# A change to a kernel

A Trainium2 kernel in Tile. Each change is traced through the code before it is run; then its result is given, and at the end why.

## The inputs

From the reference program:

~~~python
kernel_name = 'mk_gnn_preln_d1_gnn_r8_ca77dd'
_drawn_inputs = setup_inputs
def setup_inputs(seed: int=0):
    np.random.seed(seed)
    _w = jnp.asarray
    def _rec_inputs():
        import jax
        import jax.numpy as jnp
        _gk = jax.random.key(seed)
        x = -0.000202 + 1 * jax.random.normal(jax.random.fold_in(_gk, 1), (6250, 128), jnp.float32)
        src = jax.random.randint(jax.random.fold_in(_gk, 2), (200000,), 0, 6250, jnp.int32)
        dst = jnp.minimum((6250 * jax.random.uniform(jax.random.fold_in(_gk, 3), (200000,)) ** 2.0).astype(jnp.int32), 49999)
        _o = jnp.argsort(dst, stable=True)
        src = src[_o]
        dst = dst[_o]
        edge_attr_20 = jax.random.uniform(jax.random.fold_in(_gk, 11), (200000, 20), jnp.float32, 0.0, 1)
        edge_weight1 = jax.random.uniform(jax.random.fold_in(_gk, 13), (200000, 1), jnp.float32, 0.0, 1)
        return (x, src, dst, edge_attr_20, edge_weight1)
    x, src, dst, edge_attr_20, edge_weight1 = _rec_inputs()
    def _L0_gnn_setup():
        import jax, jax.numpy as jnp
        import numpy as np
        N_ATOMS = 6250
        N_PAIRS = 200000
        F = 128
        NF = 128
        RBF = 20
        LOG2 = float(np.log(2.0))
        def shifted_softplus(x):
            return jax.nn.softplus(x) - LOG2
        key = jax.random.key(seed)
        ks = jax.random.split(key, 12)
        inv = lambda n: 1.0 / np.sqrt(n)
        return {'atomic_embedding': jax.random.normal(ks[0], (N_ATOMS, F), jnp.float32), 'pair_indices': jax.random.randint(ks[1], (2, N_PAIRS), 0, N_ATOMS, jnp.int32), 'f_ij': jax.random.uniform(ks[2], (N_PAIRS, RBF), jnp.float32), 'f_ij_cutoff': jax.random.uniform(ks[3], (N_PAIRS, 1), jnp.float32), 'W_in': jax.random.normal(ks[4], (F, NF), jnp.float32) * inv(F), 'W_f1': jax.random.normal(ks[5], (RBF, NF), jnp.float32) * inv(RBF), 'b_f1': jnp.zeros((NF,), jnp.float32), 'W_f2': jax.random.normal(ks[6], (NF, NF), jnp.float32) * inv(NF), 'b_f2': jnp.zeros((NF,), jnp.float32), 'W_o1': jax.random.normal(ks[7], (NF, F), jnp.float32) * inv(NF), 'b_o1': jnp.zeros((F,), jnp.float32), 'W_o2': jax.random.normal(ks[8], (F, F), jnp.float32) * inv(F), 'b_o2': jnp.zeros((F,), jnp.float32)}
    _L0_gnn_all = _L0_gnn_setup()
    _L0_gnn_in = {k: v for k, v in _L0_gnn_all.items() if k in ('W_in', 'W_f1', 'b_f1', 'W_f2', 'b_f2', 'W_o1', 'b_o1', 'W_o2', 'b_o2')}
    del _L0_gnn_all
    return {'x': x, 'src': src, 'dst': dst, 'edge_attr_20': edge_attr_20, 'edge_weight1': edge_weight1, 'L0_gnn_W_in': _L0_gnn_in['W_in'], 'L0_gnn_W_f1': _L0_gnn_in['W_f1'], 'L0_gnn_b_f1': _L0_gnn_in['b_f1'], 'L0_gnn_W_f2': _L0_gnn_in['W_f2'], 'L0_gnn_b_f2': _L0_gnn_in['b_f2'], 'L0_gnn_W_o1': _L0_gnn_in['W_o1'], 'L0_gnn_b_o1': _L0_gnn_in['b_o1'], 'L0_gnn_W_o2': _L0_gnn_in['W_o2'], 'L0_gnn_b_o2': _L0_gnn_in['b_o2']}
def setup_inputs(seed=0):
    import zlib
    import numpy as np
    out = dict(_drawn_inputs(seed))
    spreads = {'L0_gnn_b_f1': (0.0, 0.1),
     'L0_gnn_b_f2': (0.0, 0.1),
     'L0_gnn_b_o1': (0.0, 0.1),
     'L0_gnn_b_o2': (0.0, 0.1)}
    factors = {}
    for name, (base, spread) in spreads.items():
        noise = np.random.default_rng([zlib.crc32(name.encode()), seed]).standard_normal(out[name].shape)
        drawn = base * np.exp(spread * noise) if base else spread * noise
        out[name] = jnp.asarray(drawn.astype(out[name].dtype))
    for name, factor in factors.items():
        out[name] = (out[name] * factor).astype(out[name].dtype)
    return out
~~~

## The kernel

This version passes the check below. Parts that the changes do not touch are left out, as marked.

~~~python
from contextlib import ExitStack
import concourse.bass as bass
import concourse.tile as tile
from concourse import mybir
from concourse._compat import with_exitstack
F32 = mybir.dt.float32
BF16 = mybir.dt.bfloat16
I32 = mybir.dt.int32
I16 = mybir.dt.int16
F16 = mybir.dt.float16
AF = mybir.ActivationFunctionType
ALU = mybir.AluOpType
AX = mybir.AxisListType
PSUM = bass.MemoryType.PSUM
DRAM = bass.MemoryType.DRAM
SP = mybir.EngineType.SP
EPS = 1e-5
P = 128
SC = 1024
SEG = 512
GRP = 16
CAP = 32
BCAP = 16
OVC = 128
SLOTS = GRP * BCAP + OVC
MP0 = 2
MPGAPS = (2,)
MPEND = 1
RND = 8
RLAST = 2
RKQ = 8
ULAG = 7
AT = {
    "pm": (1, "D2"), "rem1": (2, "DM"), "rem2": (2, "DR"), "ext": (2, "AX"), "p0": (3, "PE2"), "p1": (3, "PE2"),
    "p2": (4, "PE1"), "p3": (4, "PE1"), "o0": (4, "A0"), "o1": (4, "A0"), "o2": (5, "L"), "o3": (5, "A0"), "rg0": (4, "A1"), "rg1": (5, "A1"),
    "over_pe": (1, "PE1"), "over_out": (1, "PE1"), "over_idx": (5, "DM"), "over_dg": (6, "L"), "over_row": (6, "PE2"),
    "over_eq": (1, "D0"), "over_sum": (8, "PE2"), "over_copy": (1, "A0"), "over_ji": (2, "DM"), "over_int": (3, "AX"),
# ... lines 38 to 44 stand in the diff
    "l_ji": (1, "DM"), "l_int": (4, "L"),
}
UCLASS = 0
LSHIFT = 0
MAGIC = 12582912.0
BIG = 1024
SW = 16
LEARLY = 12
LLAG = 12
LASTLAG = 5
LCAP = 7
# ... lines 56 to 62 stand in the diff
HB = 64
NR = 3 * WIN
NACC = 4
# ... lines 66 to 72 stand in the diff
             wo2, consts, ident, cmap, out, n_edges):
    nc = tc.nc
    N = out.shape[0]
    NP = x.shape[0]
    NB, RB, BE = fB.shape
    EP = NB * BE
    KF = 6 * RB
    K1 = KF + 3
    FE = RB * BE // P
    NSC = EP // SC
    HALF = NSC // 2
    spread = big(NSC)
    NCH = -(-n_edges // P)
    NQ = -(-NCH // 4)
    NPT = NP // P
    groups = node_groups(NP)
    tgroups = [(g * 512, min(4, (NP - g * 512) // P)) for g in range(-(-NP // 512))]
    NG = len(groups)
    caps = base_caps(NP, NSC)
    ACC_R = NP + P
    GN = NP // GRP
    ZR = 10 if ACC_R % 10 == 0 else 1
    ZEARLY = 3
    K1_END, K2_END, K3_END = 0, 16, 100
    Z2, Z3 = range(ZR), range(14, 14 + 3 * ZR, 3)
    mpq = sorted_quads(NQ)
    mpi = {q: n for n, q in enumerate(mpq)}
    rounds = unit_rounds(mpq)
    uslots = unit_slots(rounds)
    units = {i for us in uslots for i in us}
    mbufs = [max(len(qs) + sum(q > qs[-1] and q + 4 <= us[2 * j + 1] for q in mpq) for qs, us in zip(rounds, uslots))
             for j in range(2)]
    splain = [q for q in range(NQ) if q not in mpi]
    plain = {q: n for n, q in enumerate(splain)}
    NS = len(splain)
    SR = -(-NS // 2)
    LB, LE = listed(NS) if spread else (0, 0)
    CE = min(128, EP // P) if spread else EP // P
    CB = min(4 * NS + 64, EP // P) if spread else 0
# ... lines 112 to 127 left out
    cp = ctx.enter_context(tc.tile_pool(name="cp", bufs=1))
# ... lines 129 to 131 left out
    ld = edge.enter_context(tc.tile_pool(name="ld", bufs=3))
    wk = edge.enter_context(tc.tile_pool(name="wk", bufs=2))
    sp_ = edge.enter_context(tc.tile_pool(name="sp", bufs=4))
    ps = edge.enter_context(tc.tile_pool(name="ps", bufs=2, space=PSUM))
# ... lines 136 to 145 left out
    fmax = cp.tile([P, NB], F32, name="fmax")
# ... lines 147 to 149 left out
    fst = {}
# ... lines 151 to 230 left out
    def prep_norm(g):
# ... lines 232 to 238 left out
        xn = wk.tile([P, 2, P], F32, tag="rm", name="xn", bufs=1)
        for t in range(T):
            nc.vector.tensor_scalar(xn[:, t], pst["x", g][:, t], pst[g]["mv"][:, t, 0:1], rs[:, t:t + 1],
                                    op0=ALU.subtract, op1=ALU.mult)
# ... lines 243 to 251 left out
        h = wk.tile([P, 2, P], F32, tag="h", name="h", bufs=1)
        nc.scalar.activation(h[:, :T], pst[g]["hps"][:, :T], AF.Relu)
        pst[g]["h"] = h
    def prep_mm(g):
        T = groups[g][1]
        xps = ps.tile([P, 4, P], F32, tag="B", name="xps", bufs=4)
        for t in range(T):
            nc.tensor.matmul(xps[:, t, :], pst[g]["h"][:, t, :], win_sb, start=True, stop=True)
        pst[g]["xs"] = xps
    def prep_x1(g):
        T = groups[g][1]
        x3 = wk.tile([P, 2, 3, P], BF16, tag="x3", name="x3", bufs=1)
        nc.scalar.copy(x3[:, :T, 0], pst[g]["xs"][:, :T])
        pst[g]["x3"] = x3
    def prep_rm(g):
        T = groups[g][1]
        rm = wk.tile([P, 2, P], F32, tag="rm", name="rm", bufs=1)
        nc.vector.tensor_tensor(rm[:, :T], pst[g]["xs"][:, :T], pst[g]["x3"][:, :T, 0], op=ALU.subtract)
        pst[g]["rm"] = rm
    def prep_x2(g):
        T = groups[g][1]
        nc.scalar.copy(pst[g]["x3"][:, :T, 1], pst[g]["rm"][:, :T])
    def prep_x3(g):
        o, T = groups[g]
        w = T * P
        x3 = pst[g]["x3"]
        nc.vector.tensor_tensor(x3[:, :T, 2], pst[g]["rm"][:, :T], x3[:, :T, 1], op=ALU.subtract)
        tab_write(g)
    def tab_write(g):
        o, T = groups[g]
        nc.sync.dma_start(tab[o * 3:(o + T * P) * 3, :].rearrange("(p t k) f -> p t k f", t=T, k=3),
                          pst[g]["x3"][:, :T])
        del pst[g]
    def fb_load(b):
        t_ = ld.tile([P, FE], F32, tag="fb", name="fb", bufs=2)
        nc.sync.dma_start(t_, fB[b].rearrange("r e -> (r e)").rearrange("(p e) -> p e", p=P))
        fst[b] = {"f": t_}
# ... lines 289 to 308 stand in the diff
        pp, hh, nh = s % HALF, s // HALF, min(SC, NQ * SEG - s * SC) // SEG
        top = caps[s]
        u = s % 2
        if u == 0:
            late["rb"] = ld.tile([P, 2, SEG], BF16, tag="rb", name="rb", bufs=2)
        rb, ft = late["rb"], fts[s // 2 % len(fts)]
        if s < 2 or u == 0:
            c = 1 if s < 2 else 2
            n = min(c * SC, NQ * SEG - s * SC)
            b, o = s * SC // BE, s * SC % BE
            for g, m in FPARTS:
                nc.sync.dma_start(ft[g * RB:(g + m) * RB, u * SC:u * SC + n],
                                  fsd[b, :m].rearrange("g (r e) -> (g r) e", r=RB)[:, o:o + n])
            for j in range(2):
                nc.sync.dma_start(rb[j * HB:(j + 1) * HB, u:u + c], reld[s:s + c, j * SEG:(j + 1) * SEG].unsqueeze(0)
                                  .to_broadcast([HB, c, SEG]))
        wn = ld.tile([P, 2, P], BF16, tag="wn", name="wn")
        m = SEG // seg_of(s)
        _, regs = nc.values_load_multi_w_load_instructions(
            base_3[pp:pp + 1, hh, 0:m * nh], engines=[SP], min_val=0, max_val=3 * top,
            skip_runtime_bounds_check_because="three times a place clamped on the chip to [0, top]")
        for k in range(m * nh):
            j, c = divmod(k, m)
            nc.sync.dma_start(wn[j * HB:j * HB + NR, c, :], tab[bass.ds(regs[k], NR), :])
        loads[s] = (ft[:, u * SC:(u + 1) * SC], rb[:, u], wn)
    def s1_pe(q):
        ft = loads[q // 2][0]
        j = q % 2
        z = ps.tile([P, 512], F32, tag="A", name="z", bufs=4)
        nc.tensor.matmul(z, ws, ft[:K1, j * SEG:(j + 1) * SEG], start=True, stop=True)
        st.setdefault(q, {})["z"] = z
    def s1_exp(q):
        a = wk.tile([P, 512], F32, tag="e", name="a", bufs=3)
        nc.scalar.activation(a, st[q]["z"], AF.Exp)
        st[q]["a"] = a
    def s1_ln(q):
        a = st[q]["a"]
        nc.scalar.activation(a, a, AF.Ln, bias=half, scale=0.5)
    def s1_oh(q):
        if q % 2 == 0:
            rb = loads[q // 2][1]
            oh = wk.tile([P, 512], BF16, tag="oh", name="oh")
            v = slice(0, min(2, NQ - q) * HB)
            nc.vector.tensor_scalar(oh[v], rb[v], rowid[v], None, op0=ALU.is_equal)
            late["oh"] = oh
        st[q]["oh"] = late["oh"]
    sbs = {}
    def sb_load(k):
        n = min(2, NS - 2 * k) * SEG
        t_ = ld.tile([P, 2 * SEG], I16, tag="sb", name="sb", bufs=4)
        nc.sync.dma_start(t_[:, :n], src16[k:k + 1, :n].to_broadcast([P, n]))
        sbs[k] = t_
    def plainq(q):
        return q not in mpi and not LB <= plain[q] < LE
    def s1_eq(q):
        if not plainq(q):
            return
        n = plain[q]
# ... lines 367 to 373 stand in the diff
                                    v[:, 2 * b * P:2 * (b + 1) * P].rearrange("p (i t) -> p t i", t=2),
                                    srcT_sb[:, n * 4 + 2 * b:n * 4 + 2 * b + 2].unsqueeze(2).to_broadcast([P, 2, P]),
                                    op=ALU.is_equal)
        st[q]["eq"] = eq
    lst = {}
    def l_base(w):
        return ACC_R + P * (NW - 1 - w)
    def l_eq(k):
        n = 2 * k
        eq = wk.tile([P, 4, P, 2], BF16, tag="eql", name="eql", bufs=2)
        nc.vector.tensor_tensor(eq, sbs.pop(k).rearrange("p (b i t) -> p b i t", b=4, t=2),
                                srcT_sb[:, n * 4:n * 4 + 8].rearrange("p (b t) -> p b t", t=2).unsqueeze(2)
                                .to_broadcast([P, 4, P, 2]), op=ALU.is_equal)
        lst["eq", k] = eq
    def l_count(g):
        t = ps.tile([P, 512], F32, tag="B", name="lcnt", bufs=4)
        for k in range(2):
            eq = lst.pop(("eq", 2 * g + k))
            for c in range(8):
                nc.tensor.matmul(t[:, 8 * k + c:8 * k + c + 1], eq[:, c // 2, :, c % 2], wgtb, start=True, stop=True)
        lst["cnt", g] = t
    def l_dup(w, g):
        if g == 0:
            lst["dup", w] = sp_.tile([P, 4 * SW], F32, tag="ldup", name="ldup", bufs=2)
        gg = (LB + SW * w) // 4 + g
        nc.vector.tensor_scalar(lst["dup", w][:, 16 * g:16 * g + 16], lst.pop(("cnt", gg))[:, :16], wgt2, None,
                                op0=ALU.is_ge)
    def l_scan(w):
        n = 4 * wsize[w]
        dup = lst["dup", w][:, :n]
        j = sp_.tile([P, 4 * SW], F32, tag="lj", name="lj", bufs=1)[:, :n]
        nc.vector.tensor_tensor_scan(j, dup, dup, 0.0, op0=ALU.add, op1=ALU.max)
        jd = sp_.tile([P, 4 * SW], BF16, tag="ljd", name="ljd", bufs=1)[:, :n]
        nc.vector.tensor_tensor(jd, j, dup, op=ALU.mult)
        tot = sp_.tile([P, 1], BF16, tag="ltot", name="ltot", bufs=1)
        nc.vector.tensor_copy(tot, j[:, n - 1:])
        lst["j", w], lst["jd", w], lst["tot", w] = j, jd, tot
    def l_before(w):
        t = ps.tile([P, 512], F32, tag="B", name="lpre", bufs=4)
        nc.tensor.matmul(t[:, 0:1], tri, lst.pop(("tot", w)), start=True, stop=True)
        lst["pre", w] = t
    def l_index(w):
        n0 = 4 * (LB + SW * w)
        n = 4 * wsize[w]
        dup, j, pre = lst.pop(("dup", w))[:, :n], lst.pop(("j", w)), lst.pop(("pre", w))[:, 0:1]
# ... lines 419 to 423 left out
        nc.vector.tensor_scalar(bad, row, float(P), None, op0=ALU.is_gt)
        nc.vector.scalar_tensor_tensor(bad, j, float(LCAP), bad, op0=ALU.is_gt, op1=ALU.max)
        nc.vector.tensor_scalar(row, row, float(l_base(w) - 1), None, op0=ALU.add)
        nc.vector.scalar_tensor_tensor(j, row, trash, bad, op0=ALU.subtract, op1=ALU.mult)
        nc.vector.tensor_tensor(row, row, j, op=ALU.subtract)
# ... lines 429 to 433 left out
    def l_id(w):
        n0 = 4 * (LB + SW * w)
        jd = lst.pop(("jd", w))
# ... lines 437 to 444 left out
        nc.vector.tensor_tensor(two[:, :, 1], own, two[:, :, 0], op=ALU.subtract)
        lst["two", w] = two
    def l_place(w):
        t = ps.tile([P, 512], F32, tag="B", name="lid", bufs=4)
        oh, two = lst.pop(("oh", w)), lst.pop(("two", w))
# ... lines 450 to 453 left out
    def l_take(w):
        nc.vector.tensor_reduce(idl[:, w:w + 1], lst.pop(("lid", w))[:, 0:2], axis=AX.X, op=ALU.add)
# ... lines 456 to 461 left out
    def l_start(j):
        mp["L", j] = {"so": idl[:, j:j + 1]}
    def l_dg(j):
        dg = wk.tile([P, P], F32, tag="ldg", name="ldg", bufs=1)
        nc.scalar.mul(dg, idt, idl[:, j:j + 1])
        mp["L", j]["dg"] = dg
    def l_same(j):
        eq = wk.tile([P, P], F32, tag="leq", name="leq", bufs=1)
        nc.vector.tensor_scalar(eq, mp["L", j].pop("row")[:, :P], idl[:, j:j + 1], None, op0=ALU.is_equal)
        mp["L", j]["eq"] = eq
    def l_sum(j):
        t = ps.tile([P, 512], F32, tag="B", name="lsum", bufs=4)
        for k in range(NACC):
            nc.tensor.matmul(t[:, :P], mp["L", j]["eq"], lst["m", j][:, k], start=(k == 0), stop=(k == NACC - 1))
        nc.tensor.matmul(t[:, P:P + 1], mp["L", j]["eq"], wgt, start=True, stop=True)
        mp["L", j]["sum"] = t
    def l_copy(j):
        s = sp_.tile([P, 132], F32, tag="os", name="os", bufs=6)
        nc.scalar.copy(s[:, :P + 1], mp["L", j].pop("sum")[:, :P + 1])
        mp["L", j]["os"] = s
    def l_ji(j):
        jd = sp_.tile([P, 2], F32, tag="ojd", name="ojd", bufs=5)
        nc.vector.tensor_scalar(jd[:, 0:1], idl[:, j:j + 1], trash, None, op0=ALU.subtract)
        nc.vector.scalar_tensor_tensor(jd[:, 1:2], mp["L", j]["os"][:, P:P + 1], wgt2, jd[:, 0:1], op0=ALU.is_lt,
                                       op1=ALU.mult)
        mp["L", j]["jd"] = jd
# ... lines 488 to 492 left out
        xg = ps.tile([P, 4, P], F32, tag="A", name="xg", bufs=4)
        W = ps.tile([P, 4, P], F32, tag="A", name="W", bufs=4)
# ... lines 495 to 506 left out
    def s2_copy(q):
        xc = wk.tile([P, 4, P], F32, tag="xc", name="xc")
        for c in range(4):
            nc.scalar.mul(xc[:, c, :], st[q]["xg"][:, c, :], late["c", q // CQ][:, 4 * (q % CQ) + c:4 * (q % CQ) + c + 1])
# ... lines 511 to 520 left out
    def s3_pe(q):
# ... lines 522 to 525 left out
        for h in range(2):
            pp = ps.tile([P, 2, 256], F32, tag="B", name="pp", bufs=4)
            for c in range(2):
                k = 2 * h + c
                nc.tensor.matmul(pp[:, c, :129], st[q]["eq"][:, k, :], m[:, k, :129], start=True, stop=True)
            st[q]["p"].append(pp)
    def s3_copy(q, h):
# ... lines 533 to 536 left out
        nc.scalar.copy(st[q]["s"][:, 2 * h:2 * h + 2, :129], st[q]["p"][h][:, :, :129])
    def s3_idx(q):
# ... lines 539 to 543 left out
        if late.get("jg") != g:
            late["jg"] = g
            late["jd"] = sp_.tile([P, 16], F32, tag="jd", name="jd", bufs=2)
            n16 = min(16, 4 * NS - 16 * g)
            nc.vector.tensor_scalar(late["jd"][:, :n16], srcT_sb[:, 16 * g:16 * g + n16], trash, None,
                                    op0=ALU.subtract)
        k = 4 * (plain[q] % 4)
        jd = late["jd"][:, k:k + 4]
# ... lines 552 to 570 left out
    def scatter(s, ji, rows=ACC_R):
        k = acc_of(sc_n[0])
        sc_n[0] += 1
        nc.gpsimd.indirect_dma_start(out=accs[k][:rows, :], out_offset=bass.IndirectOffsetOnAxis(ap=ji, axis=0), in_=s,
                                     in_offset=None, compute_op=ALU.add)
    rk = {}
    mp = {}
    def rank_group(r):
# ... lines 579 to 582 left out
        nc.vector.tensor_scalar(srcf[:, :nc4], srcT_sb[:, o:o + nc4], float(GN // 2), None, op0=ALU.subtract)
# ... lines 584 to 586 left out
        nc.vector.tensor_scalar(cnt, cnt, MAGIC, MAGIC, op0=ALU.add, op1=ALU.subtract)
# ... lines 588 to 592 left out
    def rank_local(r):
# ... lines 594 to 597 left out
        nc.scalar.copy(ext[:, :nc4, 2], rk[r]["cnt"])
# ... lines 599 to 619 left out
    def rank_own(r):
        n = rk[r]["n"]
        rank = wk.tile([P, 4 * RKQ], F32, tag="rank", name="rank", bufs=1)[:, :n]
        nc.vector.tensor_reduce(rank, rk[r]["ps"][:, :n * GRP].rearrange("p (x g) -> p x g", g=GRP), axis=AX.X,
# ... lines 624 to 631 left out
    def rank_slot(r):
# ... lines 633 to 639 left out
        nc.vector.scalar_tensor_tensor(tn, po, float(BIG + GRP * BCAP), a, op0=ALU.add, op1=ALU.subtract)
        nc.vector.tensor_tensor(tn, tn, ov, op=ALU.mult)
        nc.vector.tensor_tensor(a, a, tn, op=ALU.add)
        nc.vector.scalar_tensor_tensor(tn, po, float(OVC), ov, op0=ALU.is_ge, op1=ALU.mult)
        pos = wk.tile([P, 4 * RKQ], F32, tag="pos", name="pos")
        nc.vector.scalar_tensor_tensor(pos[:, :n], tn, 4096.0, a, op0=ALU.mult, op1=ALU.add)
        o = 4 * (NS + RKQ * r)
        nc.vector.tensor_copy(dropT[:, o:o + n], tn)
        rk[r] = {"pos": pos, "ext": rk[r]["ext"]}
    def perm_oh(q):
        r, j = divmod(mpi[q], RKQ)
        pm = pg.tile([P, 4, SLOTS], BF16, tag="pm", name="pm")
        for c in range(4):
            nc.vector.tensor_scalar(pm[:, c], iotp, rk[r]["pos"][:, 4 * j + c:4 * j + c + 1], None,
                                    op0=ALU.is_equal)
        mp.setdefault(q, {})["pm"] = pm
    def high(t):
        return t.bitcast(BF16)[:, :, 1::2]
    def part_new(q):
        mp.setdefault(q, {})["pt"] = pg.tile([P, 4, MW], F32, tag="pt", name="pt")
        return mp[q]["pt"]
    def part_rem(q, k):
        pt = mp[q]["pt"]
        a = pt[:, :, (k - 1) * P:k * P]
        nc.vector.tensor_tensor(pt[:, :, k * P:(k + 1) * P], a, high(a), op=ALU.subtract)
        if k == 2:
            del st[q]
    def part_ext(q):
        r, j = divmod(mpi[q], RKQ)
        nc.scalar.copy(mp[q]["pt"][:, :, 3 * P:MW], rk[r]["ext"][:, 4 * j:4 * j + 4])
    def permute(q, k):
        h, s = divmod(k, 2)
        t = ps.tile([P, 512], F32, tag="B", name="pq", bufs=4)
        for c in (2 * h, 2 * h + 1):
            nc.tensor.matmul(t[:, :MW], mp[q]["pm"][:, c, s * P:(s + 1) * P], high(mp[q]["pt"][:, c:c + 1, :MW])[:, 0],
                             start=(c == 2 * h), stop=(c == 2 * h + 1))
        mp[q]["q", k] = t
# ... lines 677 to 683 stand in the diff
        for j in range(2):
            if h == 0:
                mp[q]["ms", j] = wk.tile([P, 2, MW], BF16, tag=f"ms{j}", name="mst", bufs=mbufs[j])
            nc.sync.dma_start(mp[q]["ms", j][h::2].rearrange("p s f -> p (s f)"),
                              sg[j * HB:(j + 1) * HB].rearrange("p s f -> p (s f)"))
    def over_pe(q):
        qs = mpq[mpi[q] // 2 * 2:mpi[q] + 1]
        t = ps.tile([P, 512], F32, tag="B", name="po", bufs=4)
        for p in qs:
            for c in range(4):
                nc.tensor.matmul(t[:, :PW], mp[p]["pm"][:, c, GRP * BCAP:], high(mp[p]["pt"][:, c:c + 1, :PW])[:, 0],
                                 start=(p == qs[0] and c == 0), stop=(p == q and c == 3))
        mp[q]["po"] = t
    def over_out(q):
        nc.scalar.copy(mos[mpi[q] // 2 % 2][:, :PW], mp[q].pop("po")[:, :PW])
    def over_idx(q):
        mo = mos[mpi[q] // 2 % 2]
        so = sp_.tile([P, 1], F32, tag="ovs", name="ovs", bufs=5)
        nc.vector.scalar_tensor_tensor(so, mo[:, PW - 1:PW], float(GN), mo[:, PW - 2:PW - 1], op0=ALU.mult, op1=ALU.add)
        mp[q]["so"] = so
    def over_dg(q):
        jd = sp_.tile([P, 2], F32, tag="ojd", name="ojd", bufs=5)
        nc.scalar.activation(jd[:, 0:1], mp[q]["so"], AF.Identity, bias=off)
        mp[q]["jd"] = jd
    def over_row(q):
        t = ps.tile([P, 512], F32, tag="B", name="orow", bufs=4)
        if q in mpi:
            mo = mos[mpi[q] // 2 % 2]
            for k in range(2):
                nc.tensor.matmul(t[:, :P], mo[:, PW - 2 + k:PW - 1 + k].to_broadcast([P, P]), unit2[:, k],
                                 start=(k == 0), stop=(k == 1))
        else:
            nc.tensor.matmul(t[:, :P], onesf, mp[q]["dg"], start=True, stop=True)
        mp[q]["row"] = t
    def over_eq(q):
        eq = wk.tile([P, P], BF16, tag="oeq", name="oeq", bufs=1)
        nc.vector.tensor_scalar(eq, mp[q].pop("row")[:, :P], mp[q]["so"], None, op0=ALU.is_equal)
        mp[q]["eq"] = eq
    def over_sum(q):
        t = ps.tile([P, 512], F32, tag="B", name="osum", bufs=4)
        mo = mos[mpi[q] // 2 % 2]
        nc.tensor.matmul(t[:, :P + 4], mp[q]["eq"], mo[:, 2 * P:], start=True, stop=False)
        nc.tensor.matmul(t[:, :P], mp[q]["eq"], mo[:, P:2 * P], start=False, stop=False)
        nc.tensor.matmul(t[:, :P], mp[q]["eq"], mo[:, :P], start=False, stop=True)
        mp[q]["sum"] = t
    def over_copy(q):
        s = sp_.tile([P, 132], F32, tag="os", name="os", bufs=6)
        nc.scalar.copy(s[:, :P + 4], mp[q].pop("sum")[:, :P + 4])
# ... lines 732 to 769 left out
    def unit_evac(r, s):
        for g, t in enumerate(un.pop((r, s))):
# ... lines 772 to 777 left out
    def s3_scatter(q):
# ... lines 779 to 787 left out
        del st[q]
    idx = {}
    late = {}
# ... lines 791 to 794 left out
    def c_load(b):
# ... lines 796 to 798 left out
        late["c", b] = t_
    def src_cols(a, b):
        t_ = wk.tile([P, b - a], I32, tag="lm", name="srci", bufs=2)
        nc.sync.dma_start(t_, srcT[:, a:b])
        late["srci", a] = t_
    def src_narrow(a, b, eng):
        eng.tensor_copy(srcT_sb[:, a:b], late["srci", a])
    def src_rows(tag, cast_tag):
        src_i = pg.tile([SR, SC], I32, tag=tag, name="src_i")
        nc.sync.dma_start(src_i, srci[:SR, :])
        late["src_i"] = src_i, cast_tag
    def src_cast(eng):
        src_i, tag = late.pop("src_i")
# ... lines 812 to 814 left out
    with tc.manual_schedule():
# ... lines 816 to 846 left out
        nc.vector.memset(onesb, 1.0)
        def split3(dst, src, rows, c0, tag):
            p = wk.tile([rows, 3, P], BF16, tag="e", name=f"{tag}_parts", bufs=3)
            r = wk.tile([rows, P], F32, tag="xc", name=f"{tag}_rem")
            nc.vector.tensor_copy(p[:, 0], src)
            nc.vector.tensor_tensor(r, src, p[:, 0], op=ALU.subtract)
            nc.vector.tensor_copy(p[:, 1], r)
            nc.vector.tensor_tensor(p[:, 2], r, p[:, 1], op=ALU.subtract)
            nc.vector.tensor_scalar(dst, p[:, 0], con[:rows, c0:c0 + 1], None, op0=ALU.mult)
            for k in range(1, 3):
                nc.vector.scalar_tensor_tensor(dst, p[:, k], con[:rows, c0 + k:c0 + k + 1], dst, op0=ALU.mult,
                                               op1=ALU.add)
        def rel(s, lo, hi, tag, pool=wk, **kw):
            dst_sb = idx[s, lo]
            we = seg_of(s * HALF)
            k0, k1 = lo // we, hi // we
            b_ = base_i[:, s, k0:k1]
            nc.vector.tensor_scalar(b_, dst_sb[:, ::we], con[:HALF, 5 + s:6 + s], 0.0, op0=ALU.min, op1=ALU.max)
            nc.vector.tensor_scalar(base_3[:, s, k0:k1], b_, 3.0, None, op0=ALU.mult)
            rel_f = wk.tile([HALF, hi - lo], F32, tag="f3", name="rel_f", bufs=2)
            nc.vector.tensor_tensor(
                rel_f.rearrange("p (h e) -> p h e", e=we), dst_sb.rearrange("p (h e) -> p h e", e=we),
                b_.unsqueeze(2).to_broadcast([HALF, k1 - k0, we]), op=ALU.subtract)
            rel_b = pool.tile([HALF, hi - lo], BF16, tag=tag, name="rel_b", **kw)
            nc.vector.tensor_scalar(rel_b, rel_f, 255.0, None, op0=ALU.min)
            nc.sync.dma_start(reld[s * HALF:(s + 1) * HALF, lo:hi], rel_b)
            return rel_f
        def rel_ext(k, rel_f):
            nc.vector.tensor_reduce(ext[:, k:k + 1], rel_f, axis=AX.X, op=ALU.max)
            nc.vector.tensor_reduce(ext[:, 3 + k:4 + k], rel_f, axis=AX.X, op=ALU.min)
        prep_stat(0)
        prep_rs0(0)
        fb_1(0)
        prep_norm(0)
        prep_tp(0)
        fb_2(0)
# ... lines 883 to 889 stand in the diff
        prep_rm(0)
        prep_x2(0)
        prep_x3(0)
        src_cast(nc.gpsimd)
        ws = cp.tile([K1, P], BF16, name="ws")
        split3(ws, w1f, K1, 7, "w1")
        load_sc(0)
        b2p = cp.tile([P, P], BF16, name="b2p")
        split3(b2p, bf, P, 10, "b2")
        b2rep = cp.tile([P, 4, P], BF16, name="b2rep")
        nc.gpsimd.tensor_copy(b2rep, b2p.unsqueeze(1).to_broadcast([P, 4, P]))
        for j in range(ZEARLY, ZR):
            zero_piece(nc.gpsimd, 0, j)
        ms = []
        for i in range(2):
            m_ = cp.tile([P, 4, 132], F32, name=f"m{i}")
            nc.vector.tensor_copy(m_[:, :, 128:129], wgt.unsqueeze(1).to_broadcast([P, 4, 1]))
            ms.append(m_)
        idl = cp.tile([P, max(NW, 1)], F32, name="idl")
        iotl = cp.tile([P, P + LCAP], F16, name="iotl")
        def consts_late():
            nc.vector.memset(dropT, 0.0)
            for ext_ in exts:
                nc.vector.memset(ext_, 0.0)
            nc.vector.tensor_scalar(tri, iot[:, :P], lane, None, op0=ALU.is_gt)
            nc.vector.tensor_scalar(trib, iot[:, :P], lane, float(BIG), op0=ALU.is_equal, op1=ALU.mult)
# ... lines 916 to 922 stand in the diff
            nc.vector.tensor_scalar(unit2[:, 1], iot[:, :P], lane, float(GN), op0=ALU.is_equal, op1=ALU.mult)
            for mo_ in mos:
                nc.vector.tensor_copy(mo_[:, PW:PW + 1], wgt)
            nc.vector.tensor_scalar(iotl, iotw[:, GN // 2:GN // 2 + P + LCAP], float(LCAP - 1), None, op0=ALU.subtract)
        sb_load(0)
        if NQ > 2:
            load_sc(1)
            gate = cp.tile([1, 1], BF16, name="gate")
            nc.gpsimd.tensor_copy(gate, loads[1][2][0:1, 0, 0:1])
        for j in range(ZR):
            zero_piece(nc.gpsimd, 1, j)
        if NB > 1:
            fb_load(1)
        hooks = {}
        def at(i, point, fn, *a):
            hooks.setdefault((i, point), []).append((fn, a))
        def put(name, base, fn, *a, busy=()):
            d, point = AT[name]
            i = max(clear(base + d, busy) if busy else base + d, 0)
            at(i, point, fn, *a)
            return i
        def run(i, point):
            for fn, a in hooks.pop((i, point), []):
# ... lines 946 to 951 stand in the diff
                at(i, "L", src_cols, a, b)
                at(i + 4, "D2", src_narrow, a, b, nc.vector)
        for b in range(1, -(-NQ // CQ)):
            at(CQ * b - CQ // 2, "L", c_load, b)
        def half_load(k):
            t_ = wk.tile([HALF, SEG], I32, tag="lm", name="half", bufs=2)
            nc.sync.dma_start(t_, dstr[HALF:2 * HALF, k * SEG:(k + 1) * SEG])
            idx[1, k * SEG] = t_
        def half_piece(k):
            lo, hi = k * SEG, (k + 1) * SEG
            rel_ext(1 + k, rel(1, lo, hi, "x3", bufs=1))
        for k in range(2):
            at(HALF_AT + 8 * k if spread else 0, "L", half_load, k)
            at(HALF_AT + 8 * k + 3 if spread else 0, "D2", half_piece, k)
        for j in range(ZR):
            at(Z2[j] if spread else 0, "L", zero_piece, nc.sync, 2, j)
        for j in range(ZR):
            at(Z3[j] if spread else 0, "L", zero_piece, nc.sync, 3, j)
        for g in range(1, NG):
            if not spread:
                xt_load(g)
                for fn in (prep_stat, prep_rs0, prep_norm, prep_tp, prep_relu, prep_mm, prep_x1, prep_rm, prep_x2,
                           prep_x3):
                    fn(g)
                continue
            t0 = prep_start(g)
            at(t0 - 3, "L", xt_load, g)
            put("stat", t0, prep_stat, g)
            put("rs0", t0, prep_rs0, g)
            put("norm", t0, prep_norm, g)
            put("tp", t0, prep_tp, g)
            put("relu", t0, prep_relu, g)
            put("mm", t0, prep_mm, g)
            put("x1", t0, prep_x1, g)
            put("rm", t0, prep_rm, g)
            put("x2", t0, prep_x2, g)
            put("x3", t0, prep_x3, g)
        for b in range(1, NB):
            t0 = 2
            if b > 1:
# ... lines 992 to 994 left out
                at(max(6, t0 - 6), "L", fb_load, b)
            if b > 1:
                at(max(8, t0 + AT["fmax"][0]), AT["fmax"][1], fb_max, b)
            else:
                at(7, "D2", fb_max, b)
            put("f1", t0, fb_1, b)
            put("f2", t0, fb_2, b)
            put("f3", t0, fb_3, b)
            put("f4", t0, fb_4, b)
        busy = units | {prep_start(g) + k for g in range(1, NG) for k in range(5)}
        mid = clear(NQ // 2, busy, 2) - 6 if spread else 0
# ... lines 1006 to 1010 left out
        def late_bias():
            nc.vector.tensor_scalar(nbo1, bo1_sb, -1.0, None, op0=ALU.mult)
            bb = wk.tile([P, 1, P], F32, tag="rm", name="bb", bufs=1)
# ... lines 1014 to 1016 left out
            late["bps"] = bps
        def late_add():
            nc.vector.tensor_tensor(bo2b, bo2b, late["bps"][:, 0], op=ALU.add)
        def bound_abs():
            t_ = wk.tile([K1, P], F32, tag="h", name="wabs", bufs=1)
            nc.scalar.activation(t_, w1f, AF.Abs)
            v_ = wk.tile([K1, P], F32, tag="rm", name="wsel", bufs=1)
            nc.vector.tensor_copy(v_, con[:K1, 15:16].to_broadcast([K1, P]))
            late["wabs"] = t_, v_
        def bound_sum():
            t_ = ps.tile([P, 512], F32, tag="B", name="gps", bufs=4)
            nc.tensor.matmul(t_[:, :P], late["wabs"][1], late["wabs"][0], start=True, stop=True)
            late["gps"] = t_
        def bound_max():
            nc.vector.tensor_reduce(zcol[:, 0:1], late["gps"][:, :P], axis=AX.X, op=ALU.max)
        def large_own():
            nc.vector.tensor_reduce(zcol[:, 1:2], fmax, axis=AX.X, op=ALU.max)
            nc.vector.scalar_tensor_tensor(zcol[:, 1:2], zcol[:, 1:2], 1.0, zcol[:, 0:1], op0=ALU.max, op1=ALU.mult)
            nc.vector.tensor_scalar(zcol[:, 2:3], zcol[:, 1:2], ZMAX, None, op0=ALU.is_gt)
        def large_any():
            t_ = ps.tile([P, 512], F32, tag="B", name="lps", bufs=4)
            nc.tensor.matmul(t_[:, 0:1], onesf, zcol[:, 2:3], start=True, stop=True)
            late["lps"] = t_
        def large_all():
            nc.vector.tensor_scalar(zcol[:, 3:4], late["lps"][:, 0:1], 0.0, None, op0=ALU.is_gt)
        def r0_load(g):
            o, T = tgroups[g]
            t_ = ld.tile([P, 4, P], F32, tag="fb", name="r0t", bufs=2)
# ... lines 1045 to 1056 left out
        def x_load(k):
            tag, n = (("pt", 3), ("pt", 3), ("pm", 2), ("pm", 2))[k]
            t_ = pg.tile([P, MW, 4] if tag == "pt" else [P, 4, 2 * P], F32, tag=tag, name="xl")
# ... lines 1060 to 1073 left out
        if spread:
            k = clear(mid + 9, busy, 2)
            at(k - 1, "D2", bound_abs)
            at(k, "PE2", bound_sum)
            at(k + 1, "D0", bound_max)
            k = clear(NQ - 1, busy, 2)
            at(k - 1, "D2", large_own)
            at(k, "PE2", large_any)
            at(k + 1, "D0", large_all)
        else:
            for fn in (bound_abs, bound_sum, bound_max):
                at(0, "D0", fn)
            for fn in (large_own, large_any, large_all):
                at(NQ + 1, "D0", fn)
        at(mid, "L", late_loads)
        at(mid + 6 if spread else 0, "PE2", late_bias)
        at(mid + 7 if spread else 0, "D0", late_add)
        xl = {}
        for k in range(4):
            at(mpq[-1] + 7 + k, "L", x_load, k)
        for g in range(10, len(tgroups)):
            at(max(NQ + 1, mpq[-1] + 11), "L", x_last, g)
        for g in range(len(tgroups)):
            at(mpq[-1] + (10 if g < 10 else 7) + g, "D2", x_bias, g)
        r0_at = 0
        for g in range(len(tgroups)):
            i = clear(max(r0_at + 1, ret_at + 12), units)
            r0_at = i
            at(i - 2, "L", r0_load, g)
            at(i, "PE2", r0_tp, g)
            at(i + 1, "D0", r0_add, g)
        for r in range(1 if min(2, NQ) and spread else 0, -(-len(mpq) // RKQ)):
# ... lines 1106 to 1118 left out
        for k in range(1, -(-NS // 2)):
            if not LB <= 2 * k < LE:
                at(max(0, splain[2 * k] - 4), "L", sb_load, k)
        for w in range(NW):
            for g in range(wsize[w] // 4):
# ... lines 1124 to 1127 left out
                for k in range(2):
                    kk = (LB + SW * w + 4 * g) // 2 + k
                    at(max(0, i + k - 2), "L", sb_load, kk)
# ... lines 1131 to 1141 left out
            at(i, "L", l_start, w)
            put("l_dg", i, l_dg, w)
            at(i, "PE2", over_row, ("L", w))
            put("l_same", i, l_same, w)
            k = clear(i + AT["l_sum"][0], units)
            at(k - 1, "L", l_load, w)
# ... lines 1148 to 1150 left out
            k = put("l_int", k, over_int, ("L", w))
            at(k, "S", over_scatter, ("L", w))
        if LE:
            for k in range(NACC):
                at(LZERO[k], "L", zero_list, k)
        for q in mpq:
# ... lines 1157 to 1160 left out
            if q + 4 in units:
# ... lines 1162 to 1165 left out
                for h in range(2):
                    at(q + 4, "L", regroup, q, h)
# ... lines 1168 to 1198 left out
        first = min(2, NQ) if spread else 0
# ... lines 1200 to 1231 left out
        for i in range(max(NQ + 7, last + 22, r0_end + 2, lend + 24)):
            if i % 2 == 0 and i // 2 + 2 <= (NQ - 1) // 2:
                load_sc(i // 2 + 2)
            run(i, "L")
            run(i, "D0")
# ... lines 1237 to 1261 left out
            run(i, "A1")
            if first <= i - 1 < NQ:
                s2_copy(i - 1)
            run(i, "AX")
# ... lines 1266 to 1270 left out
            run(i, "DR")
# ... lines 1272 to 1279 left out
            run(i, "A2")
            run(i, "D2")
# ... lines 1282 to 1289 left out
    nc.vector.tensor_reduce(dmax, dropT, axis=AX.X, op=ALU.max)
# ... lines 1291 to 1293 left out
    fps = ps.tile([1, 8], F32, tag="A", name="fps", bufs=4)
# ... lines 1295 to 1297 left out
    nc.vector.tensor_reduce(flag1, fps[:, 0:7], axis=AX.X, op=ALU.max)
# ... lines 1299 to 1304 left out
    with tc.For_i(0, redo, 1):
# ... lines 1306 to 1313 left out
        with tc.For_i(0, trips, 1) as ci:
# ... lines 1315 to 1325 left out
            _, (cr,) = nc.values_load_multi_w_load_instructions(
                cm, engines=[SP], min_val=0, max_val=EP // P - 1,
                skip_runtime_bounds_check_because="a column of the table")
            nc.sync.dma_start(xcol, dropd[:, bass.ds(cr, 1)])
            sb = wk.tile([P, P], I32, bufs=1, tag="oeq", name="fsb")
            nc.sync.dma_start(sb, srcr.rearrange("s e -> (s e)")[bass.ds(ci * P, P)].unsqueeze(0).to_broadcast([P, P]))
            ft = wk.tile([P, P], BF16, tag="oh", name="fft")
            nc.vector.memset(ft[96:P, :], 1.0)
            fsel = fsd.rearrange("b g (r e) -> b (g r) e", r=RB)
            for g, m in FPARTS:
                nc.sync.dma_start(ft[g * RB:(g + m) * RB, :], fsel[bass.ds(ci // (BE // P), 1), :m * RB,
                                                                   bass.ds((ci % (BE // P)) * P, P)]
                                  .rearrange("o m e -> (o m) e"))
            x3 = wk.tile([P, 3, P], BF16, tag="pt", name="fx3")
            nc.gpsimd.indirect_dma_start(out=x3.rearrange("p k f -> p (k f)"), out_offset=None,
                                         in_=tab.rearrange("(n k) f -> n (k f)", k=3),
                                         in_offset=bass.IndirectOffsetOnAxis(ap=dcol[:, 0:1], axis=0))
            ok = wk.tile([P, 4], F32, bufs=1, tag="ok", name="ok")
            nc.vector.tensor_scalar(ok[:, 0:1], rcol, float(WIN), None, op0=ALU.is_ge)
            nc.vector.tensor_scalar(ok[:, 1:2], rcol, 0.0, None, op0=ALU.is_lt)
            nc.vector.tensor_tensor(ok[:, 2:3], ok[:, 0:1], ok[:, 1:2], op=ALU.add)
            nc.vector.tensor_tensor(ok[:, 2:3], ok[:, 2:3], zcol[:, 3:4], op=ALU.max)
            nc.vector.scalar_tensor_tensor(ok[:, 3:4], ok[:, 2:3], xcol, ccol, op0=ALU.max, op1=ALU.mult)
            xw = wk.tile([P, P], F32, bufs=1, tag="rm", name="fxw")
            nc.vector.tensor_tensor(xw, x3[:, 0], x3[:, 1], op=ALU.add)
            nc.vector.tensor_tensor(xw, xw, x3[:, 2], op=ALU.add)
            z = ps.tile([P, P], F32, tag="A", name="fz", bufs=4)
            nc.tensor.matmul(z, ws, ft[:K1, :], start=True, stop=True)
            e = wk.tile([P, P], F32, tag="a", name="fe")
            nc.scalar.activation(e, z, AF.Abs)
            nc.scalar.activation(e, e, AF.Exp, scale=-1.0)
            nc.scalar.activation(e, e, AF.Ln, bias=half, scale=0.5)
            a = wk.tile([P, P], F32, tag="a", name="fa")
            nc.vector.scalar_tensor_tensor(a, z, 0.0, e, op0=ALU.max, op1=ALU.add)
            W = ps.tile([P, P], F32, tag="A", name="fW", bufs=4)
            nc.tensor.matmul(W, onesb[HB:], b2rep[HB:, 0, :], start=True, stop=False)
            nc.tensor.matmul(W, a, w2, start=False, stop=True)
# ... lines 1363 to 1369 stand in the diff
            s = wk.tile([P, P], F32, bufs=1, tag="dg", name="fs")
            nc.scalar.copy(s, pp[:, :P])
            dlt = wk.tile([P, 2], F32, bufs=1, tag="dlt", name="dlt")
            nc.vector.tensor_scalar(dlt[:, 0:1], scol, trash, None, op0=ALU.subtract)
            nc.vector.scalar_tensor_tensor(dlt[:, 1:2], pp[:, 128:129], wgt2, dlt[:, 0:1], op0=ALU.is_lt, op1=ALU.mult)
            ji = wk.tile([P, 1], I32, bufs=1, tag="fji", name="fji")
            nc.vector.tensor_scalar(ji, dlt[:, 1:2], trash, None, op0=ALU.add)
            nc.gpsimd.indirect_dma_start(out=accs[1][:, :], out_offset=bass.IndirectOffsetOnAxis(ap=ji[:, 0:1], axis=0),
                                         in_=s, in_offset=None, compute_op=ALU.add)
    edge.close()
    la = ctx.enter_context(tc.tile_pool(name="la", bufs=TAIL_AHEAD + 2))
    tk = ctx.enter_context(tc.tile_pool(name="tk", bufs=3))
    pt = ctx.enter_context(tc.tile_pool(name="pt", bufs=2, space=PSUM))
    with tc.manual_schedule():
        tl = {}
        tails = [(o, min(T, 2), g, 0) for g, (o, T) in enumerate(tgroups[:1])]
        tails += [(o + 2 * P, T - 2, g, 2) for g, (o, T) in enumerate(tgroups[:1]) if T > 2]
        SPLIT = len(tails)
        tails += [(o, T, g, 0) for g, (o, T) in enumerate(tgroups)][1:]
        TG = len(tails)
        WARM = min(SPLIT + 1, TG)
        def t_load(g, k):
            o, T = tails[g][:2]
            t_ = la.tile([P, 4, P], F32, tag=f"a{k}", name="ta_in")
            eng = nc.scalar if g < SPLIT and (g + k) % 2 == 0 else nc.sync
            eng.dma_start(wide(t_[:, :T], T), rows(accs[k], o, T))
            tl.setdefault(g, {})[k] = t_
        def t_sum1(g):
            T = tails[g][1]
            a2 = tl[g][2]
            eng = nc.vector if g < SPLIT else nc.gpsimd
            eng.tensor_tensor(a2[:, :T], a2[:, :T], tl[g][3][:, :T], op=ALU.add)
        def t_sum2(g):
            T = tails[g][1]
            a1 = tl[g][1]
            eng = nc.vector if g < SPLIT or (g - SPLIT) % 2 == 0 else nc.gpsimd
            eng.tensor_tensor(a1[:, :T], a1[:, :T], tl[g][2][:, :T], op=ALU.add)
# ... lines 1407 to 1418 left out
        def t_cp(g):
            o, T = tails[g][:2]
            oT = tk.tile([P, 4, P], F32, tag="oT", name="oT")
            if g < WARM:
                nc.scalar.copy(oT[:, :T], tl[g]["tp"][:, :T])
# ... lines 1424 to 1454 left out
        def t_out(g):
# ... lines 1456 to 1472 left out
            del tl[g]
# ... lines 1474 to 1538 left out
def prep_start(g):
    busy = unit_its(sorted_quads(4 * PREP_GAP * (g + 8)))
    return clear(7 + PREP_GAP * (g - 1), busy, 2) - 1
# ... lines 1542 to 1561 left out
    be = 4 * SC
# ... lines 1563 to 1633 left out
~~~

## The check

Each version is built for the chip and then run in the instruction-level simulator with its race detector on. The run must end, and the outputs must be finite and agree with the reference within bounds. A version can fail by a data race, a semaphore race, a deadlock, NaN or inf, wrong values, a read of memory that it has not written, or a refusal by the build. The simulator fills memory that was never written with NaN and refuses most reads of bytes that still belong to an earlier tile. Tile gives a tile its slot at its first write; tiles of one tag take their slots in the order in which the code first writes them, while other ready work may be reordered; a deadlock over slots is found when the kernel is built. The race detector takes semaphore waits and drains, with what follows from them, as order. Queue order serves between TensorE's matmuls and transposes, except in the row-tile case below; on another engine it does not order a compute instruction's write after an earlier compute instruction's read, whatever the distance. It also counts as data races, when nothing orders them, two engines on one PSUM bank and 32-partition quadrant, reads included; two matmuls from different row tiles of one tiling mode into one bank and quadrant; and two Pool instructions in which different Q7 cores both read or both write the same 16 partitions, the cores being counted from each operand's start partition. A wait on an engine's compute instruction covers its earlier compute instructions. Most reads of SBUF or PSUM bytes last written under another tensor's name are refused, padding included.

## Change 1, to the kernel above

~~~diff
--- before.py
+++ after.py
@@ -38,7 +38,7 @@
     "so0": (-4, "D2"), "so1": (-2, "D2"), "so2": (-1, "DR"), "evac": (1, "DM"), "unit": (0, "PE2"), "rk_group": (-6, "DR"),
     "rk_local": (-2, "D2"), "rk_count": (-5, "PE2"), "rk_own": (-4, "D0"), "rk_over": (-2, "PE2"), "rk_slot": (-1, "D1"),
     "stat": (-1, "DR"), "rs0": (0, "AX"), "norm": (0, "D2"), "tp": (1, "PE2"), "relu": (2, "AE"), "mm": (2, "PE1"),
-    "x1": (3, "L"), "rm": (3, "D0"), "x2": (3, "A2"), "x3": (4, "DR"), "fmax": (-4, "D2"), "f1": (0, "A1"),
+    "x1": (3, "L"), "rm": (3, "D0"), "x2": (3, "A2"), "x3": (4, "DR"), "fmax": (3, "D2"), "f1": (0, "A1"),
     "f2": (0, "D2"), "f3": (1, "A2"), "f4": (1, "D2"), "l_eq": (1, "DM"), "l_count": (2, "PE2"), "l_dup": (1, "D0"),
     "l_scan": (1, "D1"), "l_before": (1, "PE2"), "l_index": (1, "D0"), "l_id": (2, "DR"), "l_place": (4, "PE2"),
     "l_take": (1, "D0"), "l_dg": (0, "AE"), "l_same": (1, "D0"), "l_sum": (1, "PE2"), "l_copy": (1, "L"),
@@ -56,7 +56,7 @@
 LZERO = (9, 11, 13, 41)
 PW = 387
 MW = 388
-PREP_GAP = 9
+PREP_GAP = 15
 TAIL_AHEAD = 6
 WIN = 21
 WSEG = 256
@@ -66,7 +66,7 @@
 FPARTS = ((0, 3), (3, 2), (5, 1))
 CQ = 16
 EARLY_N = 256
-ZMAX = 60.0
+ZMAX = 59.5
 HALF_AT = 64
 @with_exitstack
 def tile_gnn(ctx: ExitStack, tc: tile.TileContext, x, fB, cT, srcT, srcr, srci, dstr, win_, wf1, wf2, bias, bo1c, wo1,
@@ -289,20 +289,19 @@
     def fb_1(b):
         f3 = wk.tile([P, 3, FE], BF16, tag="f3", name="f3", bufs=2)
         nc.scalar.copy(f3[:, 0], fst[b]["f"])
-        fst[b]["f3"] = f3
+        fst[b]["f3"] = late["f3", b] = f3
     def fb_max(b):
-        nc.vector.tensor_reduce(fmax[:, b:b + 1], fst[b]["f"] if b in fst else late["fb"], axis=AX.X, op=ALU.max, apply_absolute_value=True)
+        nc.vector.tensor_reduce(fmax[:, b:b + 1], late["f3", b][:, 0], axis=AX.X, op=ALU.max, apply_absolute_value=True)
     def fb_2(b):
-        fr = wk.tile([P, FE], F32, tag="fr", name="fr", bufs=1)
-        nc.vector.tensor_tensor(fr, fst[b]["f"], fst[b]["f3"][:, 0], op=ALU.subtract)
-        fst[b]["fr"] = fr
+        fr = fst[b]["f"]
+        nc.vector.tensor_tensor(fr, fr, fst[b]["f3"][:, 0], op=ALU.subtract)
     def fb_3(b):
-        nc.scalar.copy(fst[b]["f3"][:, 1], fst[b]["fr"])
+        nc.scalar.copy(fst[b]["f3"][:, 1], fst[b]["f"])
     def fb_4(b):
         f3 = fst[b]["f3"]
-        nc.vector.tensor_tensor(f3[:, 2], fst[b]["fr"], f3[:, 1], op=ALU.subtract)
+        nc.vector.tensor_tensor(f3[:, 2], fst[b]["f"], f3[:, 1], op=ALU.subtract)
         nc.sync.dma_start(fsd[b].rearrange("g (p e) -> p g e", p=P), f3)
-        late["fb"] = fst.pop(b)["f"]
+        del fst[b]
     def seg_of(s):
         return SEG if spread and s < HALF else WSEG
     def load_sc(s):
@@ -367,7 +366,7 @@
         if n < min(LB, NP // SEG):
             eq = accT[:, n * SEG:(n + 1) * SEG].rearrange("p (c f) -> p c f", c=4)
         else:
-            eq = wk.tile([P, 4, P], F32, tag="eq", name="eq", bufs=3)
+            eq = wk.tile([P, 4, P], F32, tag="eq", name="eq", bufs=4)
         v = sbs[n // 2][:, n % 2 * SEG:(n % 2 + 1) * SEG]
         for b in range(2):
             nc.vector.tensor_tensor(eq[:, 2 * b:2 * b + 2],
@@ -677,7 +676,7 @@
     def perm_out(q, k):
         h, s = divmod(k, 2)
         if s == 0:
-            mp[q]["sg", h] = wk.tile([P, 2, MW], BF16, tag="eq", name="sg", bufs=3)
+            mp[q]["sg", h] = wk.tile([P, 2, MW], BF16, tag="eq", name="sg", bufs=4)
         nc.scalar.copy(mp[q]["sg", h][:, s], mp[q].pop(("q", k))[:, :MW])
     def regroup(q, h):
         sg = mp[q].pop(("sg", h))
@@ -883,7 +882,6 @@
         prep_relu(0)
         prep_mm(0)
         fb_3(0)
-        fb0 = fst[0]["f"]
         fb_4(0)
         rel0 = rel(0, 0, SC, "pt", pool=pg)
         prep_x1(0)
@@ -916,7 +914,6 @@
             nc.vector.tensor_tensor(trib, trib, tri, op=ALU.add)
             nc.vector.tensor_scalar(iotp, iot, float(BIG), None, op0=ALU.add)
         def consts_later():
-            nc.vector.tensor_reduce(fmax[:, 0:1], fb0, axis=AX.X, op=ALU.max, apply_absolute_value=True)
             nc.vector.memset(onesf, 1.0)
             nc.vector.tensor_copy(wgtb, wgt)
             nc.vector.tensor_scalar(unit2[:, 0], iot[:, :P], lane, None, op0=ALU.is_equal)
@@ -946,6 +943,7 @@
                 fn(*a)
         at(6 if spread else 0, "D2", rel_ext, 0, rel0)
         at(5 if spread else 0, "D2", consts_later)
+        at(1 if spread else 0, "D2", fb_max, 0)
         if CE < EP // P:
             w = (CE + 4 * NS) // 2
             for i, a, b in ((8, CE, w), (10, w, 4 * NS), (13, CB, EP // P)):
@@ -1363,7 +1361,7 @@
             m = wk.tile([P, 132], F32, tag="xc", name="fm")
             nc.vector.tensor_copy(m[:, 128:129], wgt)
             nc.vector.scalar_tensor_tensor(m[:, :P], W, ok[:, 3:4], xw, op0=ALU.mult, op1=ALU.mult)
-            eq = wk.tile([P, P], F32, tag="eq", name="feq", bufs=3)
+            eq = wk.tile([P, P], F32, tag="eq", name="feq", bufs=4)
             nc.vector.tensor_tensor(eq, sb, scol.to_broadcast([P, P]), op=ALU.is_equal)
             pp = ps.tile([P, 132], F32, tag="B", name="fpp", bufs=4)
             nc.tensor.matmul(pp[:, :129], eq, m[:, :129], start=True, stop=True)
~~~

### Trace

1. The hunks in order.
 - AT: "fmax" moves from (-4, "D2") to (3, "D2").
 - PREP_GAP goes from 9 to 15. It moves all the prep hooks (tags rm, h, x3, PSUM tag B) and the `tab` writes.
 - ZMAX goes from 60.0 to 59.5.
 - fb_1 to fb_4 and fb_max: the `f3` tile is kept in `late["f3", b]`, fb_max reads its plane 0 in BF16, the remainder is formed in place in the `fb` tile, and tag `fr` goes.
 - Tag `eq` has 4 buffers in place of 3, at three sites (s1_eq, perm_out, fallback).
 - `fb0` goes, the reduce leaves consts_later, and `fb_max(0)` is hooked at (1, "D2").

2. Sizes. W_f1 has 20 rows, so K1 = 6·20 + 3 = 123 with RB = 20. With `be = 4 * SC` = 4096, FE = 20·4096/128 = 640. With 200000 edges, NCH = 1563 and NQ = 391. A block covers 8 quads, so NB is about 49.

3. Space. Dropping `fr` frees 640·4 = 2560 bytes per partition. A fourth `eq` slot adds 4·128·4 = 2048; `sg` needs 2·388·2 = 1552 and fits. The net is 512 bytes fewer, and the space question closes.

4. In-place remainder. fb_1 reads `f` on ScalarE. fb_2 is `tensor_tensor(fr, fr, fst[b]["f3"][:, 0], ...)` on VectorE, and it reads what fb_1 wrote. Could it overwrite `f` before fb_1 has finished reading? No: its read of f3 plane 0 needs fb_1 complete. fb_3 reads the remainder on ScalarE after the VectorE write, and fb_4 reads both. Output and first input are the same elements, one for one, in F32 with a BF16 second input; a two-input op has no 2-port mode by the Trainium skill's VectorE page, so exact overlap is harmless. The split planes keep the same values.

5. Readers of `f` after fb_2. The old fb_max read raw `f` from `fst` or from `late["fb"]`; both reads are gone, as is `fb0`. The new fb_max never sees the remainder. No printed line still reads `late["fb"]` or `fst[b]["fr"]`.

6. Slots of `fb` (2). fb(0) and fb(1) come first; fb(2) loads no earlier than iteration 6 into fb(0)'s slot, whose last reader is now fb_4(0) in the prologue, earlier than the old reader in consts_later. For later b the last reader is fb_4 at t0+1 "D2", one iteration later than fb_2. Blocks are 8 quads apart, while fb(b+2) reuses the slot. That leaves ample distance.

7. Slots of `f3` (2), shared with `rel_f`. First writes run f3(0), rel_f of rel0, f3(1) at iteration 2 "A1", then f3(2). f3(1) needs f3(0)'s slot, whose new last reader is fb_max(0) at iteration 1 "D2". Is that before iteration 2 "A1" in the code? Yes: t0 = 2 for b = 1 and "f1" is (0, "A1"). VectorE needs nothing from f3(1) to reach that point, so there is no cycle. Had this hook stayed at consts_later's iteration 5, the ScalarE write at iteration 2 would have waited on later VectorE work; the new `at(1 if spread else 0, ...)` avoids that.

8. Continuing `f3`. f3(2) takes rel0's slot, released by rel_ext at 6 "D2" as before. f3(3) takes f3(1)'s slot; fb_max(1) is hooked at 7. In the middle, f3(b) is held until t0+3 and f3(b+1) comes about 8 iterations later.

9. The half pieces at HALF_AT + 3 = 67 and 75 also take `f3` slots. For a sequence f3(a), f3(b), R1, f3(c), R2: R1 takes f3(a)'s slot, whose fb_max ran at t0(a)+3, before f3(b) began. f3(c) takes f3(b)'s, released at t0(b)+3 < t0(c). R2 takes R1's slot, already read by rel_ext in the same half_piece. With t0(b) = 64 or t0(c) = 72, fb_max lands on 67 or 75 itself, yet the slot being taken is the other one. The exact t0 of b > 1 is left out; only the 8-quad spacing is used.

10. fb_max legality and values. `late["f3", b][:, 0]` is [P, 640] BF16, written by fb_1 under that tile. tensor_reduce max in BF16 with an F32 output is legal and exact on its inputs. BF16 can round a maximum down by about 2^-9, 0.2 percent; ZMAX drops 0.83 percent, which covers it. Features lie in [0, 1] and `large_own` floors the maximum at 1.0. A column of |W_f1| sums to roughly 20·0.8/√20 = 3.6, far from 59.5, so the large path stays closed on these inputs.

11. Is every `fmax` column written before large_own at about iteration 389? Block 48 holds quads from 384. load_sc for them is issued at i = 380, and fsd must be written earlier, so t0+1 < 380 and fb_max comes no later than 382. Column 0 comes from the new hook. Closed.

12. PREP_GAP and the table. prep_start(g) begins at 7 + 15(g-1) - 1, moved up by `clear`. With two tiles a group there are about 25 groups; g = 24 starts near 351 and writes `tab` near 355. The dst values follow 6250·u², so dst at quad n is about 6250·(n/391)². Group 24 (row 6144) is first needed near quad 388, loaded near i = 384. Group 10 is written near 146 and needed near 246. Group 1 is written near 10 and needed near 75. The table is ahead everywhere. Reads are bounded by `max_val=3 * top` with top from base_caps. Its body is left out; whether it uses prep_start cannot be seen, but the arithmetic leaves room, and an edge outside a window goes to the fallback through `rcol` and WIN.

13. Tag `x3` (1 buffer): prep_x1 writes at t0+3 "L", and prep_x3 and tab_write end it at t0+4 "DR". half_piece writes `rel_b` under the same tag from VectorE at 67 and 75 "D2". A prep with t0 = 64 or 72 would put that write between the two, and VectorE would wait on its own later prep_x3: a deadlock. Does it occur? The bases are 7+45 = 52 (t0 = 51 or more) and 67 (t0 = 66 or more), then 82 (81 or more). With small shifts x1/x3 fall at 54/55, 69/70 and 84/85, clear of both. A hit needs a shift of 13 from 52 or 6 from 67. The unit iterations are left out, so the shift is not computable; a round prints four slots for eight quads, which makes a shift of 6 unlikely.

14. Tags `rm` and `h` (1 buffer). late_bias sits at mid+6 and bound_abs at k-1, both derived from `busy`, which holds prep_start + 0..4 under the new gap. At k-1 a prep may be on its t0+4, but its x3 at "DR" precedes "D2". No inversion. `busy` is recomputed, so the later preps move the late work consistently.

15. PSUM tag B: xps is held from t0+2 "PE1" to t0+3 "D0". The preps now reach 355, alongside late rounds and perhaps list work. prep_start avoids units from a hypothetical longer run; the real last rounds can differ, but they lie near the end of 391. The placement lines are left out.

16. `eq` with four slots: every printed use was raised together, and a further slot only loosens waits.

17. Weighing: the riskiest new access is fb_max(0)'s read of f3(0) before the slot passes to f3(1), closed by the iteration 1 hook. What remains is a slot cycle from the moved preps on x3 or B, possible but not supported by the printed numbers. The forecast is a pass.

Verdict before the run: it passes the check (chance of passing: 77 in 100).

### Result

The version passed the check. It also gave the right result on a Trainium2 chip.

## Why change 1 passed

A near version deadlocked:

~~~text
DeadlockException: Deadlock detected!
Tile f3_463 (needed by I-464, InstTensorCopy from kernel.py::291) is waiting for a slot of tag 'f3' (without tag= or offset=, a tile's tag is its name) of pool 'wk' (bufs=2); all of that tag's slots are held by f3_166, rel_f_190.
Tile W_522 (needed by I-523, InstMatmult from kernel.py::495) is waiting for a slot of tag 'A' of pool 'ps' (bufs=4); all of that tag's slots are held by W_472, xg_471, z_458, z_478.
If the tiles on a line above must be live at the same time, raise bufs= for their tag or give some of them another tag.
  line 1628, in kernel: with tile.TileContext(nc) as tc:
~~~

From that version to this one:

~~~diff
--- before.py
+++ after.py
@@ -915,5 +915,4 @@
             nc.vector.tensor_scalar(iotp, iot, float(BIG), None, op0=ALU.add)
         def consts_later():
-            fb_max(0)
             nc.vector.memset(onesf, 1.0)
             nc.vector.tensor_copy(wgtb, wgt)
@@ -945,4 +944,5 @@
         at(6 if spread else 0, "D2", rel_ext, 0, rel0)
         at(5 if spread else 0, "D2", consts_later)
+        at(1 if spread else 0, "D2", fb_max, 0)
         if CE < EP // P:
             w = (CE + 4 * NS) // 2
~~~

Tag `f3` has two slots, and the prologue fills both: `fb_1(0)` takes one, the `rel_f` of `rel0` the other. Tile gives slots in first-write order, so `fb_1(1)`, hooked at (2, "A1"), must get the slot of `f3(0)` or that of `rel_f`, which is held until `rel_ext` at (6, "D2").

Before the change the reduce read the raw `fb` tile, so `fb_4(0)` ended the use of `f3(0)`. Now `fb_max` reads `late["f3", b][:, 0]` and prolongs it. `at(1 if spread else 0, "D2", fb_max, 0)` puts that last read ahead of `fb_1(1)`.

The near version called `fb_max(0)` in `consts_later`, at (5, "D2"). Its message shows `f3_463` waiting with `f3_166` and `rel_f_190` holding both slots: the ScalarE copy of iteration 2 waits for VectorE work of iteration 5. The rest of the cycle is likely: later ScalarE work queues behind the copy, and the VectorE work before `fb_max(0)` needs its results. The `W_522` line, with all four "A" slots held, fits that backlog. `rel_ext` stayed at 6 in the passing version, so freeing the `f3(0)` slot alone breaks the cycle. The slot rule comes from the checker's description and the message; queue order comes from the code, which stands under `tc.manual_schedule()`.

The trace in hindsight. The forecast was right. Step 7 decided it: it named the (1, "D2") hook and described the stall at iteration 5 that the near version met.

Step 10 is false in "round a maximum down by about 2^-9, 0.2 percent": BF16 has seven stored fraction bits, so half a step is up to 2^-8, 0.39 percent. ZMAX falls by 0.5/60, 0.83 percent, which still covers it. Step 1's "all the prep hooks" is too wide: `prep_start` multiplies `PREP_GAP` by g - 1, so the base of group 1 stays at 7.

Steps 8 and 9 rested on the left-out t0 of later blocks, step 12 on `base_caps`, steps 13 and 15 on unit iterations; "a shift of 6 unlikely" was a guess. The pass settles that the build finds no slot cycle on `x3`, tag B or `f3`, and that the table and values hold on these inputs.

To carry over. When a late read is moved onto a tile of a tag with few slots, find, in first-write order, the next tile of that tag that needs its slot and check that the new last read stands before that tile's writer in the manual schedule.
